# A change to a kernel

A Trainium2 kernel in raw Bass. Each change is traced through the code before it is run; then its result is given, and at the end why.

## The inputs

From the reference program:

~~~python
kernel_name = 'mk_gps_d1_gnn_r8_17e58e'
~~~

The reference program's inputs, by name, type and shape:

~~~text
x: float32 [1250, 512]
src: int32 [21250]
dst: int32 [21250]
edge_weight: float32 [21250]
L0_gnn_Wm: float32 [512, 256]
L0_gnn_bm: float32 [256]
L0_gnn_W1: float32 [512, 128]
L0_gnn_b1: float32 [128]
L0_gnn_gamma: float32 [128]
L0_gnn_beta: float32 [128]
L0_gnn_W2: float32 [128, 512]
L0_gnn_b2: float32 [512]
L0_mix_Wq: float32 [512, 512]
L0_mix_bq: float32 [512]
L0_mix_Wk: float32 [512, 512]
L0_mix_bk: float32 [512]
L0_mix_Wv: float32 [512, 512]
L0_mix_bv: float32 [512]
L0_mix_Wp: float32 [512, 512]
L0_mix_bp: float32 [512]
L0_ffn_Ws: float32 [512, 8]
L0_ffn_bs: float32 [8]
L0_ffn_W1: float32 [8, 512, 256]
L0_ffn_b1: float32 [8, 256]
L0_ffn_W2: float32 [8, 256, 512]
L0_ffn_b2: float32 [8, 512]
~~~

## The kernel

This version passes the check below. Parts that the changes do not touch are left out, as marked.

~~~python
from contextlib import ExitStack
import numpy as np
import concourse.bass as bass
import concourse.mybir as mybir
F32 = mybir.dt.float32
# ... lines 6 to 12 stand in the diff
X = mybir.AxisListType.X
N, D, NE = 1250, 512, 21250
TP, NT = 125, 10
KD = D // 128
H, DH = 8, 64
MD, GH = D // 2, D // 4
E, F = 8, 256
KF = F // 128
EC = NE // TP
CH = 128
NC = (N + E * (CH - 1)) // CH
RING = 8
PADID = 2000
W_ROW = D + 4
R_P, R_RS, R_NM = D, D + 1, D + 2
LN_EPS = 1e-5
WIN = 250
NW = N // WIN
AW = WIN + 1
NB = NT * NW
LC = 20
NL = -(-EC // LC)
NBH = NB // 2
# ... lines 36 to 49 stand in the diff
BW2 = 2 * AW
NBK = NB // 2
RESET_AT = 511
HALF = 112
# ... lines 54 to 56 left out
DT = 6
CONSTS, CW = {}, 0
for _n, _w in (("ident", 128), ("ones", 128), ("cols", WIN), ("buck", NB), ("chunks", 2), ("trash", 1),
# ... lines 60 to 63 left out
for _n, _w in (("before", 128), ("buck", 2 * NB), ("cols", WIN), ("ones", 128)):
# ... lines 65 to 79 left out
REGION = 41184
WN = 3 * D
WP = WN + MD
PAIRS = NCH // 2
# ... lines 84 to 89 stand in the diff
            return ctx.enter_context(nc.sbuf_tensor(name, shape, dt))
        def sem(name):
            return ctx.enter_context(nc.semaphore(name))
        slots = nc.dram_tensor("slots", [SLOTS, RW], F32).ap()
        x1_rows = nc.dram_tensor("x1_rows", [N, W_ROW], F32).ap()
        cst = sb("cst", [128, CW])
        hlf = sb("hlf", [128, HW], F16)
# ... lines 97 to 108 left out
        def bias(name):
# ... lines 110 to 115 left out
        before, zero_col = half("before"), half("before")[:, 0:1]
        base = (nc.sbuf_usable_end - 4 * REGION) // 32 * 32
        def place(name, col, shape, dt=F32):
            return nc.alloc_sbuf_tensor_at(name, shape, dt, offset=base + 4 * col)
# ... lines 120 to 130 left out
        wp_hi = place("wp_hi", 34264, [128, KD, D], F32R)
        wp_lo = place("wp_lo", 36312, [128, KD, D], F32R)
        qT = place("qT", 0, [128, KD, N])
        ao = k_sb
# ... lines 135 to 141 stand in the diff
        lot_tmp = place("lot_tmp", E0 + 5376, [TP, LC])
        bucket = place("bucket", E0 + 5400, [TP, NL * LC], F16)
        src_i = place("src_i", E0 + 5496, [TP, EC], I32)
        dst_i = place("dst_i", E0 + 5672, [TP, EC], I32)
        d_hi = place("d_hi", E0 + 5848, [TP, EC], I32)
        wraw = place("wraw", E0 + 6496, [TP, EC])
# ... lines 148 to 157 stand in the diff
        adj = place("adj", 0, [TP, NB * AW + SPARE * BW2])
        adjw = adj[:, 0:NB * AW].rearrange("p (t w n) -> p t w n", t=NT, w=NW)
        adjT_hi = place("adjT_hi", 13560, [TP, NT, N], F32R)
# ... lines 161 to 179 stand in the diff
        hid = place("hid", 26568, [TP, 2, 2, GH])
        hidT = place("hidT", 27080, [128, 2, WIN])
        upd = place("upd", 27584, [TP, 2, D])
        x2T = place("x2T", 28608, [128, 2, KD, TP])
# ... lines 184 to 188 left out
        row_hot = place("row_hot", 25136, [TP, NT, CH], F16)
        chunk_tag = place("chunk_tag", 25776, [TP, NT, NC], F16)
        rec_c = rec_all[:, 0:RING * W_ROW].rearrange("p (r n) -> p r n", r=RING)
        h_sb = place("h_sb", 25864, [128, 2, F])
        hT = place("hT", 26376, [128, 2, KF, CH])
        hT_hi = place("hT_hi", 26888, [128, 2, KF, CH], F32R)
        hT_lo = place("hT_lo", 27400, [128, 2, KF, CH], F32R)
# ... lines 196 to 204 left out
        top = sb("top", [TP, 4])
# ... lines 206 to 222 left out
        rs = sb("rs", [TP, NT])
        rse = sb("rse", [TP, NT])
# ... lines 225 to 245 left out
        bank = [banks[:, i, :] for i in range(8)]
# ... lines 247 to 267 left out
        ld_const, ld_half, ld_edge, ld_w, ld_bias, ld_small, ld_fold = (
            sem("ld_const"), sem("ld_half"), sem("ld_edge"), sem("ld_w"), sem("ld_bias"), sem("ld_small"),
            sem("ld_fold"))
        ld_x = [sem("ld_x0"), sem("ld_x1")]
        ld_wp, ld_w1, ld_b2, ld_bias2 = sem("ld_wp"), sem("ld_w1"), sem("ld_b2"), sem("ld_bias2")
        ld_wm = [sem(f"ld_wm{i}") for i in range(3)]
        ld_w2k = [sem(f"ld_w2k{i}") for i in range(4)]
        ld_rec = [sem(f"ld_rec{r}") for r in range(RING)]
# ... lines 276 to 283 stand in the diff
        pick_ok, lot_ok = sem("pick_ok"), sem("lot_ok")
        fold_ps, fold_hi, fold_ok = sem("fold_ps"), sem("fold_hi"), sem("fold_ok")
        w_hi_ok, w_lo_ok, xT_lo_ok, wp_hi_ok, wp_lo_ok, aoT_lo_ok = (
            sem("w_hi_ok"), sem("w_lo_ok"), sem("xT_lo_ok"), sem("wp_hi_ok"), sem("wp_lo_ok"), sem("aoT_lo_ok"))
        sum_ok, var_ok, std_ok, rstd_ok, xn_ok, xT_ps, xT_ok = (
            sem("sum_ok"), sem("var_ok"), sem("std_ok"), sem("rstd_ok"), sem("xn_ok"), sem("xT_ps"), sem("xT_ok"))
        q_ps, k_ps, v_ps, m_ps = sem("q_ps"), sem("k_ps"), sem("v_ps"), sem("m_ps")
        q_got, k_got, v_ok, m_ok = sem("q_got"), sem("k_got"), sem("v_ok"), sem("m_ok")
        top_ok, exp_ok, soft_ok, qT_ps, qT_ok, ctx_ps, ctx_ok, ctxd_zero = (
            sem("top_ok"), sem("exp_ok"), sem("soft_ok"), sem("qT_ps"), sem("qT_ok"), sem("ctx_ps"), sem("ctx_ok"),
            sem("ctxd_zero"))
        row_ps, row_ok = sem("row_ps"), sem("row_ok")
# ... lines 296 to 305 stand in the diff
        hidi_ok, comb_ok = sem("hidi_ok"), sem("comb_ok")
        hid_ps, hidc_ok, hn_ps, hvar_ok, hstd_ok, hn_ok, hT_ps, hidT_ok, upd_ps, upd_ok, relu_ok, x1_ok = (
            sem("hid_ps"), sem("hidc_ok"), sem("hn_ps"), sem("hvar_ok"), sem("hstd_ok"), sem("hn_ok"), sem("hT_ps"),
            sem("hidT_ok"), sem("upd_ps"), sem("upd_ok"), sem("relu_ok"), sem("x1_ok"))
        var2_ok, std2_ok, x2T_ps, x2T_ok, log_ps, log_ok, lexp_ok, route_ok, route_ps = (
            sem("var2_ok"), sem("std2_ok"), sem("x2T_ps"), sem("x2T_ok"), sem("log_ps"),
            sem("log_ok"), sem("lexp_ok"), sem("route_ok"), sem("route_ps"))
        fac_ok, fac_st, id_ok, exp_of = (
            sem("fac_ok"), sem("fac_st"), sem("id_ok"), sem("exp_of"))
        w2_hi_ok, w2_lo_ok, hT_hi_ok, hT_lo_ok = (
            sem("w2_hi_ok"), sem("w2_lo_ok"), sem("hT_hi_ok"), sem("hT_lo_ok"))
        xs_ok, xsT_ps, xsT_ok, h_ps, h_ok, hc_ps, gelu_ok, y_ps, y_ok, o_ok = (
            sem("xs_ok"), sem("xsT_ps"), sem("xsT_ok"), sem("h_ps"), sem("h_ok"), sem("hc_ps"), sem("gelu_ok"),
            sem("y_ps"), sem("y_ok"), sem("o_ok"))
        v_step = sem("v_step")
# ... lines 321 to 326 left out
        def ctx_copies(copy, h):
            s = slice(64 * h, 64 * h + 64)
            got = bank[7][s, 0:387].rearrange("p (k n) -> p k n", k=3)
# ... lines 330 to 335 left out
        def _(sp):
# ... lines 337 to 343 left out
            sp.wait_ge(zeros_set, 1)
            slots_v = slots.rearrange("(p a n) k -> p a (n k)", p=128, a=6)
            sp.dma_start(slots_v, zeros[:, :].unsqueeze(1).to_broadcast([128, 6, 72])).then_inc(slot_zero, 16)
# ... lines 347 to 361 left out
            sp.wait_ge(slot_st, 16 * P0)
            sp.dma_start(got[:, :, :], slots.rearrange("(p c) k -> p c k", p=128)).then_inc(ld_got, 16)
            sp.wait_ge(sort_hot, PCOLS // 2)
            sp.wait_ge(sort_act, PCOLS // 2)
# ... lines 366 to 373 left out
                split(sp, lambda a, b: x1_rows[t * TP + a:t * TP + b, 0:D], lambda a, b: rec[a:b, t, :], x1_st)
            sp.wait_ge(fac_ok, 1)
            sp.dma_start(x1_rows.rearrange("(t p) n -> p t n", p=TP)[:, :, D:W_ROW],
                         factors[:, :, :]).then_inc(fac_st, 16)
# ... lines 378 to 385 stand in the diff
                    pool.wait_ge(lot_ok, i + 1)
                for c in range(a, min(b, P0)):
                    pool.indirect_dma_start(slots, bass.IndirectOffsetOnAxis(ap=row_i[:, c:c + 1], axis=0),
                                            record[:, c, :], None).then_inc(slot_st, 16)
# ... lines 390 to 411 left out
        def _(pe):
            pe.wait_ge(ld_const, 16)
            pe.wait_ge(ld_half, 16)
            pe.wait_ge(top_col, 1)
            pe.transpose(bank[3][0:1, 0:TP], top[:, 0:1], ident[0:TP, 0:TP]).then_inc(top_row, 1)
# ... lines 417 to 423 left out
            pe.wait_ge(top_col, 2)
            pe.matmul(bank[4][0:TP, 0:1], ones[0:1, 0:TP], top[0:1, 2:3], start=True, stop=True).then_inc(top_row, 1)
# ... lines 426 to 429 left out
            pe.wait_ge(top_sb, 1)
# ... lines 431 to 478 left out
            def context(t):
# ... lines 480 to 488 left out
                for k in range(KD):
                    kk = k_sb[:, r, k * 128:(k + 1) * 128]
                    first, last = t == 0 and k == 0, t == NT - 1
                    mm = pe.matmul(ctx_at(k), kk, v_sb[:, r, k, :], start=first or (t == 0 and k == 3), stop=last,
                                   skip_group_check=True)
# ... lines 494 to 563 left out
            pe.wait_ge(mix_ok, NT)
            pe.wait_ge(col_ok, 1)
            for n in range(PCOLS // 2):
                pe.wait_ge(sort_hot, n + 1)
# ... lines 568 to 577 stand in the diff
                pe.matmul(bank[IDLE_IN][:, 0:WIN], ident, const("cols"), start=True, stop=True)
            in_at = [pe.alloc_register(f"in_at{i}") for i in range(BATCH)]
            new_at = [pe.alloc_register(f"new_at{i}") for i in range(HB)]
            def read_in(c):
                h = 0 if c + BATCH <= TP else 1
                n = min(BATCH, NCH - c)
                pe.load(in_at[0:n], at_i[h:h + 1, c - h * HALF:c - h * HALF + n])
            def read_new(p):
                n = min(HB, PAIRS - p)
                pe.load(new_at[0:n], at_i[2:3, p:p + n])
            read_new(0)
            for p in range(PAIRS):
# ... lines 590 to 595 left out
                if p >= 3:
                    pe.wait_ge(win_ok, p - 2)
                pe.matmul(flat_banks[:, bass.ds(at_new, 1)], before, zero_col, start=True, stop=False,
                          skip_group_check=True)
# ... lines 600 to 607 stand in the diff
                        mm = pe.matmul(flat_banks[:, bass.ds(at_in, AW)], s_hot[:, n % DB, i, q, :, j],
                                       d_hot[:, n % DB, q, :, j], start=False, stop=(i == WT - 1), skip_group_check=True)
                mm.then_inc(chunk_ps, 1)
            def adj_turn(t, part_):
# ... lines 612 to 619 left out
            def inward(t):
                for w in range(NW):
                    mm = pe.matmul(hid_at(w), msg[:, t, GH:MD], adjw[:, t, w, 0:WIN], start=(t == 0),
                                   stop=(t == NT - 1), skip_group_check=True)
# ... lines 624 to 626 left out
            pe.wait_ge(win_ok, PAIRS)
# ... lines 628 to 683 left out
            def both(step, w):
# ... lines 685 to 773 left out
        def _(dve):
            steps = [0]
            def own_step(ins):
                ins.then_inc(v_step, 1)
                steps[0] += 1
                dve.wait_ge(v_step, steps[0])
# ... lines 780 to 784 left out
            dve.scalar_tensor_tensor(bucket[:, 0:EC], s_hi[:, :], float(NW), d_hi[:, :], ALU.mult, ALU.add)
            dve.memset(bucket[:, EC:NL * LC], -1.0)
            dve.wait_ge(ld_w, 32)
            own_step(dve.tensor_reduce(top[:, 0:1], wraw[:, :], X, ALU.max))
            dve.engine_nop().then_inc(top_col, 1)
            dve.wait_ge(ld_half, 16)
            for i, b in enumerate(MARKED):
                a = MARKED[i - 1] if i else 0
                for n in range(a, b):
                    shape = [TP, NB, LC // 2, 2]
                    last = dve.tensor_tensor(hot[:, n, :, :].rearrange("p b (c j) -> p b c j", j=2),
                                             bucket[:, n * LC:n * LC + LC].rearrange("p (c j) -> p c j", j=2).unsqueeze(1)
                                             .to_broadcast(shape),
                                             half("buck")[0:TP, :].rearrange("p (b j) -> p b j", j=2).unsqueeze(2)
                                             .to_broadcast(shape), ALU.is_equal)
                last.then_inc(hot_ok, 1)
                if i == 0:
# ... lines 802 to 809 stand in the diff
            dve.tensor_reduce(upto[:, :].rearrange("p (a b) -> p a b", a=2),
                              banks[:, 1:3, 0:NBH * LC].rearrange("p a (b c) -> p a b c", c=LC), X, ALU.add).then_inc(count_ok, 1)
            dve.memset(prs[:, 2, :], 0.0)
            dve.wait_ge(top_row, 2)
            dve.tensor_copy(top[:, 3:4], bank[4][0:TP, 0:1]).then_inc(top_sb, 1)
            dve.wait_ge(total_ps, 1)
            own_step(dve.tensor_scalar(pr_i[:, 0, :], bank[3][0:TP, 256:256 + NB], float(CH - 1), None, ALU.add))
            own_step(dve.tensor_scalar(pr_i[:, 1, :], pr_i[:, 0, :], CH.bit_length() - 1, None,
# ... lines 818 to 820 left out
            own_step(dve.tensor_tensor(prs[:, 2, :], prs[:, 1, :], prs[:, 0, :], ALU.subtract))
            dve.wait_ge(count_ok, 1)
            own_step(dve.scalar_tensor_tensor(level[:, :], prs[:, 2, :], float(CH), upto[0:TP, :], ALU.mult, ALU.add))
            def pick(i):
# ... lines 825 to 837 left out
                with nc.allow_low_precision(reason="whole numbers up to SLOTS, one of them not zero"):
# ... lines 839 to 841 left out
                own_step(dve.tensor_scalar(slot_i[:, a:b], slot_i[:, a:b], 1.0, None, ALU.subtract))
            def finish_lot(i):
                a, b = LOTS[i]
                own_step(dve.tensor_scalar(s_hi[:, a:b], slot_i[:, a:b], CH.bit_length() - 1, None,
                                           ALU.logical_shift_right))
                own_step(dve.tensor_scalar(lot_tmp[:, 0:b - a], s_hi[:, a:b], -float(SLOTS - 1), None, ALU.mult))
                dve.scalar_tensor_tensor(row_i[:, a:b], slot_i[:, a:b], float(NCH), lot_tmp[:, 0:b - a], ALU.mult,
# ... lines 849 to 863 stand in the diff
                return dve.bn_stats(stat[:, t, :], rec[:, t, 0:D])
            pick(0)
            finish_lot(0)
            for t in range(DT):
                last = norm_stats(t)
            own_step(last)
            def chunk_tables():
                own_step(dve.tensor_copy(pr_i[:, 0, :], prs[:, 1, :]))
                dve.tensor_scalar(pr_i[:, 1, 0:NBK], pr_i[:, 0, 1:NB:2], 1, None, ALU.logical_shift_right)
                own_step(dve.tensor_scalar(pr_i[:, 1, NBK:NB], pr_i[:, 0, 1:NB:2], 1, None, ALU.subtract))
                own_step(dve.tensor_scalar(pr_i[:, 1, NBK:NB], pr_i[:, 1, NBK:NB], 1, None, ALU.logical_shift_right))
                own_step(dve.tensor_copy(prs[:, 2, :], pr_i[:, 1, :]))
                ends = prs[:, 1:2, :].to_broadcast([TP, 2, NB])
                chunks = const("chunks")[0:TP, :].unsqueeze(2).to_broadcast([TP, 2, NB])
                pair = const("chunks")[0:TP, 0:1].to_broadcast([TP, NB])
# ... lines 879 to 905 left out
            def low_part(i):
                dve.wait_ge(w_hi_ok, i + 1)
                a = i * D
                dve.tensor_tensor(w_lo[:, :, a:a + D], w_raw[:, :, a:a + D], w_hi[:, :, a:a + D],
                                  ALU.subtract).then_inc(w_lo_ok, 1)
            dve.wait_ge(fold_ps, 1)
            dve.tensor_copy(bias("m"), bank[4][0:TP, 0:MD]).then_inc(fold_ok, 1)
            dve.wait_ge(std_ok, 1)
            own_step(dve.reciprocal(rstd[:, :], std[:, :]))
            dve.scalar_tensor_tensor(nmr[:, :], mv[:, :, 0], -1.0, rstd[:, :], ALU.mult, ALU.mult).then_inc(rstd_ok, 1)
            low_part(0)
            def xT_split(t):
                dve.wait_ge(xT_ok, t + 1)
                dve.tensor_tensor(xT_lo[:, t % 2, :, :], bank[0][:, 0:KD * TP].rearrange("p (k n) -> p k n", k=KD),
                                  xT_hi[:, t % 2, :, :], ALU.subtract).then_inc(xT_lo_ok, 1)
# ... lines 921 to 923 left out
            for i in range(2):
                dve.wait_ge(fold_hi, i + 1)
                dve.tensor_tensor(w_lo[:, 2 * i:2 * i + 2, WN:WP], bank[(5, 7)[i]][:, :].rearrange("p (k n) -> p k n", k=2),
                                  w_hi[:, 2 * i:2 * i + 2, WN:WP], ALU.subtract).then_inc(fold_ok, 1)
            own_step(dve.memset(v_sb[:, :, :, 128:129], 1.0))
            dve.wait_ge(ld_bias, 16)
            for t in range(NT):
# ... lines 931 to 934 left out
                def top_of(i, b, a, ps, got_):
                    dve.wait_ge(ps, t + 1)
                    dve.tensor_tensor(a, bank[3 + i][0:TP, :], bias(b), ALU.add).then_inc(got_, 1)
# ... lines 938 to 957 left out
                dve.tensor_tensor(msg[:, t, :], bank[6][0:TP, 0:MD], bias("m"), ALU.add).then_inc(m_ok, 1)
                dve.wait_ge(exp_ok, 2 * t + 2)
                own_step(dve.reciprocal(hrec[:, :, :], hsum[:, :, :]))
                for i in range(2):
                    last = dve.tensor_tensor(heads[i], heads[i], hrec[:, i, :].unsqueeze(2).to_broadcast([TP, H, DH]),
                                             ALU.mult)
                last.then_inc(soft_ok, 1)
            dve.wait_ge(wp_hi_ok, 1)
            for k in range(KD):
                dve.tensor_tensor(wp_lo[:, k, :], wp_raw[:, k, :], wp_hi[:, k, :], ALU.subtract).then_inc(wp_lo_ok, 1)
# ... lines 968 to 972 left out
            def aoT_split(t):
                dve.wait_ge(aoT_ok, t + 1)
                dve.tensor_tensor(xT_lo[:, t % 2, :, :], bank[5 + t % 2][:, 0:KD * TP].rearrange("p (k n) -> p k n", k=KD),
                                  xT_hi[:, t % 2, :, :], ALU.subtract).then_inc(aoT_lo_ok, 1)
            def attend(t):
# ... lines 978 to 980 left out
                for hf in range(2):
                    last = dve.reciprocal(rden[:, hf, :, :], num_at(t, hf)[:, :, 128:130])
                own_step(last)
                for hf in range(2):
                    last = dve.tensor_tensor(
# ... lines 986 to 988 left out
                last.then_inc(num_used, 1)
# ... lines 990 to 996 left out
            def sort_places(n):
                if n == 0:
                    dve.wait_ge(m_ps, NT)
                    dve.wait_ge(col_ok, 1)
                if n >= 2:
                    dve.wait_ge(sort_hot, n - 1)
                    dve.wait_ge(sort_act, n - 1)
                dve.tensor_tensor(row_one[:, n % 2, :, :], col_2[0:TP, 0:CH, :], of_pair(at_2[:, 0, :], n, CH),
                                  ALU.is_equal).then_inc(sort_one, 1)
                if n >= RS:
                    dve.wait_ge(sort_ps, n - RS + 1)
                dve.tensor_tensor(chunk_1h[:, n % RS, :, :], col_2[0:TP, 0:NCH, :], of_pair(at_2[:, 1, :], n, NCH), ALU.is_equal)
            def sort_parts(n):
                shape = [TP, VD, CH, 2]
                dve.wait_ge(sort_one, n + 1)
                dve.tensor_tensor(row_1h[:, n % RS, 0:VD, :, :], row_one[:, n % 2, :, :].unsqueeze(1).to_broadcast(shape),
                                  sort_v[:, 0:VD, 2 * n:2 * n + 2].unsqueeze(2).to_broadcast(shape), ALU.mult).then_inc(sort_hot, 1)
            for t in range(NT):
                attend(t)
                if t == 0:
                    dve.wait_ge(row_ps, 1)
                    dve.wait_ge(ld_bias2, 16)
# ... lines 1019 to 1081 stand in the diff
            def turn_copy(n):
                t, part_ = n // 3, n % 3
                lo, hi = (0, 4, 8)[part_], (4, 8, 10)[part_]
                dve.wait_ge(turn_a, n + 1)
                dve.tensor_tensor(adjT_lo[t // 2][:, lo:hi, t % 2 * TP:(t % 2 + 1) * TP],
                                  turn_at(n)[0:TP, 0:(hi - lo) * TP].rearrange("p (j n) -> p j n", j=hi - lo),
                                  adjT_hi[:, lo:hi, t * TP:(t + 1) * TP], ALU.subtract).then_inc(turn_v, 1)
            def scale_in(t):
                a = msg[:, t:t + 2, GH:MD]
                dve.tensor_tensor(a, a, rinv[:, t:t + 2].unsqueeze(2).to_broadcast([TP, 2, GH]), ALU.mult).then_inc(in_ok, 1)
# ... lines 1092 to 1094 left out
            for t in range(NT):
# ... lines 1096 to 1099 left out
                if t == 5:
                    dve.wait_ge(out_split, 1)
                    dve.tensor_tensor(out_lo[:, :, 0:GH], msg[:, :, 0:GH], out_hi[:, :, :], ALU.subtract).then_inc(out_split, 1)
                last = dve.tensor_tensor(rec[:, t, :], rec[:, t, :], bias("p"), ALU.add)
            own_step(last)
            def hid_var(w):
                dve.wait_ge(hn_ps, w + 1)
                for i in range(2):
                    t = 2 * w + i
                    last = dve.tensor_scalar(comb[:, w % 2, i, :], bank[0][0:TP, (2 + i) * GH:(3 + i) * GH], rinv[:, t:t + 1], None,
# ... lines 1110 to 1114 left out
                for i in range(2):
                    last = dve.bn_stats(stat[:, 2 * w + i, :], comb[:, w % 2, i, :])
                own_step(last)
                for i in range(2):
                    last = dve.bn_aggr(mv[:, 2 * w + i, :], stat[:, 2 * w + i, :])
                last.then_inc(hvar_ok, 1)
            def hid_norm(w):
# ... lines 1122 to 1125 left out
                for i in range(2):
                    t = 2 * w + i
                    last = dve.tensor_scalar(hid[:, w % 2, i, :], comb[:, w % 2, i, :], mv[:, t, 0:1],
                                             rstd[:, t:t + 1], ALU.subtract, ALU.mult)
                last.then_inc(hn_ok, 1)
            def upd_bias(t):
# ... lines 1132 to 1134 left out
                dve.tensor_tensor(upd[:, t % 2, :], upd_at(t), bias("g2"), ALU.add).then_inc(upd_ok, 1)
# ... lines 1136 to 1181 left out
            dve.tensor_tensor(oh16[:, :, :], prefer, over_e(best[:, :]), ALU.is_equal).then_inc(route_ok, 1)
# ... lines 1183 to 1201 left out
            shape = [TP, NT, CH // 2, 2]
# ... lines 1203 to 1207 left out
            dve.tensor_tensor(chunk_tag[:, :, :], chunk_hot[:, :, :],
                              const("tag")[0:TP, :].unsqueeze(2).to_broadcast([TP, NT, NC]), ALU.mult).then_inc(route_ok, 1)
# ... lines 1210 to 1212 left out
            dve.tensor_scalar(own_i[:, :], ownf[:, :], float(E - 1), None, ALU.min).then_inc(exp_of, 1)
            dve.wait_ge(route_ps, 2)
            own_step(dve.tensor_scalar(idf[:, :], bank[6][:, 0:NC], -1.0, float(PADID), ALU.mult, ALU.add))
            dve.tensor_scalar(get_i[:, :], idf[:, :], float(N - 1), None, ALU.min).then_inc(id_ok, 1)
# ... lines 1217 to 1222 left out
            def finish(c):
# ... lines 1224 to 1230 left out
                dve.scalar_tensor_tensor(o_sb[:, c % 2, :], y_sb[:, c % 2, :],
                                         rec_c[:, c % RING, R_P:R_P + 1], rec_c[:, c % RING, 0:D], ALU.mult, ALU.add).then_inc(o_ok, 1)
            def hT_split(c):
                dve.wait_ge(hT_hi_ok, c + 1)
                dve.tensor_tensor(hT_lo[:, c % 2, :, :], hT[:, c % 2, :, :], hT_hi[:, c % 2, :, :],
                                  ALU.subtract).then_inc(hT_lo_ok, 1)
# ... lines 1237 to 1244 left out
                    h_copy(c + 1)
                dve.wait_ge(ld_rec[c % RING], 16 * (c // RING + 1))
                finish(c)
        @block.scalar
# ... lines 1249 to 1259 stand in the diff
            act.activation(x_sum[:, 1, :], x_sum[:, 0, :], ACT.Copy, scale=-1.0 / D).then_inc(sum_ok, 1)
            act.wait_ge(sum_ok, 3)
            for t in range(DT, NT):
                last = act.activation(q_sb[:, t - DT, :], rec[:, t, 0:D], ACT.Square, bias=x_sum[:, 1, t - DT:t - DT + 1],
                                      accum_out=x_sum[:, 2, t - DT:t - DT + 1])
            last.then_inc(sum_ok, 1)
            act.wait_ge(sum_ok, 4)
            act.activation(mv[:, DT:NT, 1], x_sum[:, 2, :], ACT.Copy, scale=1.0 / D).then_inc(var_ok, 1)
            def high_part(i):
                act.wait_ge(ld_wm[i], 16)
                a = i * D
                act.activation(w_hi[:, :, a:a + D], w_raw[:, :, a:a + D], ACT.Copy).then_inc(w_hi_ok, 1)
            high_part(0)
            act.wait_ge(var_ok, DT + 1)
            act.activation(std[:, :], mv[:, :, 1], ACT.Sqrt, bias=const("eps")[0:TP, :]).then_inc(std_ok, 1)
            act.wait_ge(rstd_ok, 1)
            def norm(t):
                if t >= 2:
                    act.wait_ge(xT_ps, t - 1)
                act.activation(xn[:, t % 2, :], rec[:, t, 0:D], ACT.Identity, bias=nmr[:, t:t + 1],
                               scale=rstd[:, t:t + 1]).then_inc(xn_ok, 1)
            norm(0)
            def x_copy(t):
# ... lines 1283 to 1285 left out
                act.activation(xT_hi[:, t % 2, :, :],
                               bank[0][:, 0:KD * TP].rearrange("p (k n) -> p k n", k=KD), ACT.Copy).then_inc(xT_ok, 1)
            def q_copy(t):
# ... lines 1289 to 1291 left out
                act.activation(qT[:, :, t * TP:(t + 1) * TP],
                               bank[1][:, 0:KD * TP].rearrange("p (k n) -> p k n", k=KD), ACT.Copy).then_inc(qT_ok, 1)
# ... lines 1294 to 1297 left out
            for i in range(2):
                act.wait_ge(fold_ps, i + 2)
                act.activation(w_hi[:, 2 * i:2 * i + 2, WN:WP], bank[(5, 7)[i]][:, :].rearrange("p (k n) -> p k n", k=2),
                               ACT.Copy).then_inc(fold_hi, 1)
            for t in range(NT):
                if t + 1 < NT:
                    x_copy(t + 1)
                for i, a in enumerate((q_sb[:, t, :], k_sb[:, t % 2, :])):
                    act.wait_ge(top_ok, 2 * t + i + 1)
                    for h in range(H):
                        ah = a[:, h * DH:(h + 1) * DH]
                        last = act.activation(ah, ah, ACT.Exp, bias=hmax[:, i, h:h + 1], accum_out=hsum[:, i, h:h + 1])
                    last.then_inc(exp_ok, 1)
                    if i == 0 and t + 2 < NT:
                        norm(t + 2)
                if t == NT - 2:
                    act.wait_ge(ld_wp, 32)
                    act.wait_ge(pick_ok, 5)
                    act.activation(wp_hi[:, :, :], wp_raw[:, :, :], ACT.Copy).then_inc(wp_hi_ok, 1)
# ... lines 1317 to 1319 left out
                act.activation(v_sb[:, t % 2, :, 0:128], bank[5][0:TP, :].rearrange("p (k n) -> p k n", k=KD),
                               ACT.Copy).then_inc(v_ok, 1)
# ... lines 1322 to 1326 left out
            ctx_copies(lambda dst, src: act.activation(dst, src, ACT.Copy), 1).then_inc(ctx_ok, 1)
            act.wait_ge(m_ps, NT)
            act.activation(col_2[:, :, :], half("cols").unsqueeze(2).to_broadcast([128, WIN, 2]), ACT.Copy).then_inc(col_ok, 1)
            def act_parts(n):
                act.wait_ge(sort_one, n + 1)
# ... lines 1332 to 1340 stand in the diff
                if t >= 2:
                    act.wait_ge(mix_ps, t - 1)
# ... lines 1343 to 1378 stand in the diff
                    read_at(from_at, 4, p)
                out_at = act.snap(from_at[p if p < HB // 2 else (p - HB // 2) % HB], min_val=512 * WB0, max_val=512 * IDLE_OUT)
                w = act.snap(to_win[p % HB], min_val=0, max_val=TRASH + (SPARE - 1) * BW2)
                act.wait_ge(chunk_ps, p + 1)
                if p >= SPARE:
                    act.wait_ge(win_ok, p - SPARE + 1)
                act.activation(adj[:, bass.ds(w, BW2)], flat_banks[0:TP, bass.ds(out_at, BW2)], ACT.Copy
                               ).then_inc(win_ok, 1)
            def turn_copy(n):
# ... lines 1388 to 1390 left out
                act.activation(adjT_hi[:, lo:hi, t * TP:(t + 1) * TP],
                               turn_at(n)[0:TP, 0:(hi - lo) * TP].rearrange("p (j n) -> p j n", j=hi - lo),
                               ACT.Copy).then_inc(turn_a, 1)
            for t in range(NT):
                for n in range(3 * t, 3 * t + 3):
                    turn_copy(n)
                if t == 4:
                    act.activation(out_hi[:, :, :], msg[:, :, 0:GH], ACT.Copy).then_inc(out_split, 1)
# ... lines 1399 to 1402 left out
            def hid_copy(w):
# ... lines 1404 to 1408 left out
                act.activation(hido[:, w % 2, :], hid_to(w), ACT.Copy).then_inc(hidc_ok, 1)
            def hid_std(w):
                act.wait_ge(hvar_ok, w + 1)
                act.activation(std[:, 2 * w:2 * w + 2], mv[:, 2 * w:2 * w + 2, 1], ACT.Sqrt,
                               bias=const("eps")[0:TP, :]).then_inc(hstd_ok, 1)
            def hid_relu(w):
# ... lines 1415 to 1417 left out
                act.activation(hidT[:, w % 2, :], bank[1][:, 0:WIN], ACT.Relu, bias=little("beta"),
                               scale=little("gamma")).then_inc(hidT_ok, 1)
            def relu(t):
                act.wait_ge(upd_ok, t + 1)
                act.activation(upd[:, t % 2, :], upd[:, t % 2, :], ACT.Relu, scale=valid[:, t:t + 1]).then_inc(relu_ok, 1)
            def x2_copy(t):
# ... lines 1424 to 1426 left out
                act.activation(x2T[:, t % 2, :, :],
                               x2_at(t)[:, 0:KD * TP].rearrange("p (k n) -> p k n", k=KD), ACT.Copy).then_inc(x2T_ok, 1)
            def w2_high(i):
                act.wait_ge(ld_w2k[i], 16)
                act.activation(piece(w2_hi, i), piece(w2_raw, i), ACT.Copy).then_inc(w2_hi_ok, 1)
            act.wait_ge(ld_small, 16)
            def both(step, w):
# ... lines 1434 to 1464 left out
            def xs_norm(c):
# ... lines 1466 to 1468 left out
                act.activation(xs[:, c % 2, :], rec_c[:, c % RING, 0:D], ACT.Identity, bias=rec_c[:, c % RING, R_NM:R_NM + 1],
                               scale=rec_c[:, c % RING, R_RS:R_RS + 1]).then_inc(xs_ok, 1)
# ... lines 1471 to 1476 left out
            def gelu(c):
# ... lines 1478 to 1481 left out
                for f in range(KF):
                    b1 = little("b1").rearrange("p (f e) -> p f e", f=KF)
                    act.activation(hT[:, c % 2, f, :], bank[2][:, f * CH:(f + 1) * CH], ACT.Gelu,
                                   bias=b1[:, f, bass.ds(e, 1)]).then_inc(gelu_ok, 1)
# ... lines 1486 to 1563 left out
~~~

## The check

Each version is built for the chip and then run in the instruction-level simulator with its race detector on. The run must end, and the outputs must be finite and agree with the reference within bounds. A version can fail by a data race, a semaphore race, a deadlock, NaN or inf, wrong values, a read of memory that it has not written, or a refusal by the build. The simulator fills memory that was never written with NaN and refuses most reads of bytes that still belong to an earlier tile. The race detector takes semaphore waits and drains, with what follows from them, as order. Queue order serves between TensorE's matmuls and transposes, except in the row-tile case below; on another engine it does not order a compute instruction's write after an earlier compute instruction's read, whatever the distance. It also counts as data races, when nothing orders them, two engines on one PSUM bank and 32-partition quadrant, reads included; two matmuls from different row tiles of one tiling mode into one bank and quadrant; and two Pool instructions in which different Q7 cores both read or both write the same 16 partitions, the cores being counted from each operand's start partition. A wait on an engine's compute instruction covers its earlier compute instructions. Most reads of SBUF or PSUM bytes last written under another tensor's name are refused, padding included.

## Change 1, to the kernel above

~~~diff
--- before.py
+++ after.py
@@ -6,7 +6,6 @@
 I32 = mybir.dt.int32
 I16 = mybir.dt.int16
 F16 = mybir.dt.float16
-BF16 = mybir.dt.bfloat16
 F32R = mybir.dt.float32r
 ALU = mybir.AluOpType
 ACT = mybir.ActivationFunctionType
@@ -36,14 +35,14 @@
 NCH = (NE + NB * (CH - 1)) // CH + 1
 SLOTS = NCH * CH
 RW = 2
-PCOLS = 52
-EARLY = 6
+PCOLS = 58
 P0 = EC - PCOLS
-RS, VT, VD = 6, 5, 3
+RS, VT, VD = 7, 4, 3
 DIV = 1049
 BATCH = 16
 HB = BATCH // 2
-WT = 3
+WT = 2
+E_UP, E_LEAST, E_ANY = 2.0 ** 15, 2.0 ** -24, 2.0 ** 100
 PB, DB = 4, 4
 WB0, WBANKS, IDLE_IN, IDLE_OUT = 2, 4, 6, 7
 TRASH, SPARE = NB * AW, 4
@@ -84,6 +83,10 @@
 BATCHES = [(i, i + PB) for i in range(0, PAIRS - PB, PB)] + [(PAIRS - PB, PAIRS - 2), (PAIRS - 2, PAIRS)]
 LOTS = [(i * LC, min(i * LC + LC, EC)) for i in range(NL)]
 MARKED = (3, 6, 8, 9)
+PLACED = {1: 0, 3: 1, 4: 2, 6: 3, 7: 4, 9: 5}
+PARTED = {2: 0, 3: 1, 5: 2, 6: 3, 8: 4}
+SCALED = {2: 0, 4: 1, 5: 2, 7: 3, 8: 4}
+EARLY = len(PLACED)
 def build(nc, x, edge_src, edge_dst, edge_w, consts, halves, biases, small, fold, wqkv, wp, bvt, w1f, w2f, b2f, out):
     with ExitStack() as ctx:
         def sb(name, shape, dt=F32):
@@ -135,7 +138,7 @@
         E0 = 34264
         hot = place("hot", E0, [TP, NL, NB, LC], F16)
         record = place("record", E0 + 4504, [TP, EC, RW])
-        record_b = record[:, :, :].bitcast(BF16)
+        record_h = record[:, :, :].bitcast(F16)
         s_hi = place("s_hi", E0 + 4848, [TP, EC], I32)
         slot_i = place("slot_i", E0 + 5024, [TP, EC], I32)
         row_i = place("row_i", E0 + 5200, [TP, EC], I32)
@@ -148,10 +151,11 @@
         run = place("run", E0 + 5496, [TP, NB, LC], I16)
         slot_p = place("slot_p", 31704, [TP, NB, LC], I16)
         of_b = place("of_b", 31200, [TP, 4, 2, NB])
-        at_2 = place("at_2", E0 + 5496, [TP, 2, PCOLS], BF16)
-        sort_v = place("sort_v", E0 + 5560, [TP, VD + 1, PCOLS], BF16)
-        sort_r = place("sort_r", E0 + 5664, [TP, PCOLS])
-        sort_f = place("sort_f", E0 + 5720, [TP, VT - VD, PCOLS])
+        w_least = place("w_least", E0 + 6024, [TP, EC])
+        w_up = place("w_up", E0 + 6200, [TP, EC])
+        at_2 = place("at_2", E0 + 5496, [TP, 2, PCOLS], F16)
+        sort_v = place("sort_v", E0 + 5568, [TP, VT, PCOLS], F16)
+        sort_f = place("sort_f", E0 + 5712, [TP, PCOLS])
         upto = place("upto", E0 + 6672, [128, NB])
         level = place("level", E0 + 6728, [TP, NB])
         zeros = place("zeros", E0 + 6784, [128, 72])
@@ -161,19 +165,17 @@
         adjT_lo = [place(f"adjT_lo{w}", c, [TP, NT, WIN], F32R) for w, c in enumerate((32216, 0, 2512, 5024, 7536))]
         out_hi = place("out_hi", 34720, [TP, NT, GH], F32R)
         out_lo = place("out_lo", 29656, [TP, NT, MD], F32R)
-        col_2 = place("col_2", 14560, [128, WIN, 2], BF16)
-        chunk_1h = place("chunk_1h", 14816, [TP, RS, NCH, 2], BF16)
-        row_one = place("row_one", 16112, [TP, 2, CH, 2], BF16)
-        row_1h = place("row_1h", 16368, [TP, RS, VT, CH, 2], BF16)
+        col_2 = place("col_2", 14560, [128, WIN, 2], F16)
+        chunk_1h = place("chunk_1h", 14816, [TP, RS, NCH, 2], F16)
+        row_one = place("row_one", 16328, [TP, 2, CH, 2], F16)
+        row_1h = place("row_1h", 16584, [TP, RS, VT, CH, 2], F16)
         got = place("got", 32216, [128, NCH, RW])
-        got_b = got[:, :, :].bitcast(BF16)
-        table = place("table", 32648, [128, NCH])
-        rest = place("rest", 33512, [128, NCH])
-        parts = place("parts", 33728, [128, 2 + WT, NCH], BF16)
-        low_f = place("low_f", 34272, [128, NCH])
-        d_hot = place("d_hot", 16064, [128, DB, PB, AW, 2], BF16)
-        s_one = place("s_one", 20088, [128, 2, PB, CH, 2], BF16)
-        s_hot = place("s_hot", 21112, [128, DB, WT, PB, CH, 2], BF16)
+        got_h = got[:, :, :].bitcast(F16)
+        keys = place("keys", 33728, [128, 2, NCH], F16)
+        parts = place("parts", 33944, [128, PAIRS // PB, WT, 2 * PB], F16)
+        d_hot = place("d_hot", 16064, [128, DB, PB, AW, 2], F16)
+        s_one = place("s_one", 20088, [128, 2, PB, CH, 2], F16)
+        s_hot = place("s_hot", 21112, [128, DB, WT, PB, CH, 2], F16)
         hidc = place("hidc", 26064, [128, 2, WIN])
         hido = place("hido", 40664, [128, 2, WIN])
         comb = place("comb", 36008, [TP, 2, 2, GH])
@@ -276,8 +278,9 @@
         ld_got = sem("ld_got")
         slot_zero, slot_st, x1_st = sem("slot_zero"), sem("slot_st"), sem("x1_st")
         out_st = [sem("out_st0"), sem("out_st1")]
-        zeros_set, top_col, top_row, top_sb, w_exp = (
-            sem("zeros_set"), sem("top_col"), sem("top_row"), sem("top_sb"), sem("w_exp"))
+        zeros_set, top_col, top_row, top_sb, w_exp, w_up_ok, w_hi16, w_lo16 = (
+            sem("zeros_set"), sem("top_col"), sem("top_row"), sem("top_sb"), sem("w_exp"), sem("w_up_ok"),
+            sem("w_hi16"), sem("w_lo16"))
         hot_ok, count_ps, count_ok, total_ps, own_ok, own_ps, at_ok = (
             sem("hot_ok"), sem("count_ps"), sem("count_ok"), sem("total_ps"), sem("own_ok"),
             sem("own_ps"), sem("at_ok"))
@@ -296,10 +299,9 @@
         num_ps, num_used, ao_ok, aoT_ps, aoT_ok, mix_ps, mix_ok = (
             sem("num_ps"), sem("num_used"), sem("ao_ok"), sem("aoT_ps"), sem("aoT_ok"), sem("mix_ps"), sem("mix_ok"))
         sort_one, sort_act = sem("sort_one"), sem("sort_act")
-        key_ok, sort_hot, sort_ps, table_ok, part_ok, rest_ok, col_ok, one_ok, batch_ok, chunk_ps, win_ok = (
-            sem("key_ok"), sem("sort_hot"), sem("sort_ps"), sem("table_ok"), sem("part_ok"), sem("rest_ok"),
-            sem("col_ok"), sem("one_ok"), sem("batch_ok"), sem("chunk_ps"), sem("win_ok"))
-        act_hot, low_ok = sem("act_hot"), sem("low_ok")
+        key_ok, sort_hot, sort_ps, part_ok, col_ok, one_ok, batch_ok, chunk_ps, win_ok = (
+            sem("key_ok"), sem("sort_hot"), sem("sort_ps"), sem("part_ok"), sem("col_ok"), sem("one_ok"),
+            sem("batch_ok"), sem("chunk_ps"), sem("win_ok"))
         rinv_ok, in_ok, in_ps, turn_ps, turn_a, turn_v, out_split = (
             sem("rinv_ok"), sem("in_ok"), sem("in_ps"), sem("turn_ps"), sem("turn_a"), sem("turn_v"),
             sem("out_split"))
@@ -378,8 +380,19 @@
         @block.gpsimd
         def _(pool):
             pool.memset(zeros[:, :], 0.0).then_inc(zeros_set, 1)
+            pool.wait_ge(w_exp, 1)
+            pool.tensor_scalar(w_least[:, :], wraw[:, :], E_ANY, E_LEAST, ALU.mult, ALU.min)
+            pool.tensor_scalar(wraw[:, :], wraw[:, :], E_UP, None, ALU.mult).then_inc(w_up_ok, 1)
+            pool.wait_ge(w_up_ok, 1)
+            pool.tensor_tensor(w_least[:, :], w_least[:, :], wraw[:, :], ALU.subtract).then_inc(w_up_ok, 1)
+            pool.wait_ge(w_up_ok, 2)
+            pool.tensor_scalar(w_least[:, :], w_least[:, :], 0.0, None, ALU.max).then_inc(w_up_ok, 1)
+            pool.wait_ge(w_up_ok, 3)
+            pool.tensor_tensor(w_up[:, :], wraw[:, :], w_least[:, :], ALU.add).then_inc(w_up_ok, 1)
+            pool.wait_ge(w_hi16, 1)
+            pool.tensor_tensor(record_h[:, :, 3], w_up[:, :], record_h[:, :, 2], ALU.subtract).then_inc(w_lo16, 1)
+            pool.wait_ge(w_lo16, 1)
             pool.wait_ge(slot_zero, 16)
-            pool.wait_ge(w_exp, 1)
             pool.wait_ge(key_ok, 2)
             for i, (a, b) in enumerate(LOTS):
                 if a < P0:
@@ -568,10 +581,9 @@
                 pe.wait_ge(sort_act, n + 1)
                 for j in range(2):
                     for v in range(VT):
-                        to = bank[1][:, v * NCH:(v + 1) * NCH] if v < 2 else bank[0][:, 0:NCH]
-                        mm = pe.matmul(to, row_1h[:, n % RS, v, :, j], chunk_1h[:, n % RS, :, j],
-                                       start=(n == 0 and j == 0 and v in (0, 2)),
-                                       stop=(n == PCOLS // 2 - 1 and j == 1 and v in (0, 1, VT - 1)), skip_group_check=True)
+                        mm = pe.matmul(bank[1 - v // 2][:, v % 2 * NCH:(v % 2 + 1) * NCH], row_1h[:, n % RS, v, :, j],
+                                       chunk_1h[:, n % RS, :, j], start=(n == 0 and j == 0 and v % 2 == 0),
+                                       stop=(n == PCOLS // 2 - 1 and j == 1), skip_group_check=True)
                 mm.then_inc(sort_ps, 1)
             pe.wait_ge(slot_st, 16 * P0)
             for _ in range(RUN_UP):
@@ -600,8 +612,6 @@
                 n, q = batch_of(p)
                 if p == BATCHES[n][0]:
                     pe.wait_ge(batch_ok, n + 1)
-                if q == PB - 1 and n >= 1:
-                    pe.wait_ge(act_hot, n)
                 for j in range(2):
                     at_in = pe.snap(in_at[(2 * p + j) % BATCH], min_val=512 * WB0, max_val=512 * (WB0 + WBANKS - 1) + AW)
                     for i in range(WT):
@@ -802,8 +812,8 @@
                     dve.wait_ge(top_row, 1)
                     own_step(dve.tensor_reduce(top[0:1, 1:2], bank[3][0:1, 0:TP], X, ALU.max))
                     dve.tensor_scalar(top[0:1, 2:3], top[0:1, 1:2], 0.0, -1.0, ALU.max, ALU.mult).then_inc(top_col, 1)
-            dve.scalar_tensor_tensor(record_b[:, :, 0], s_hi[:, :], -float(TP), src_i[:, :], ALU.mult, ALU.add).then_inc(key_ok, 1)
-            dve.scalar_tensor_tensor(record_b[:, :, 1], d_hi[:, :], -float(WIN), dst_i[:, :], ALU.mult, ALU.add).then_inc(key_ok, 1)
+            dve.scalar_tensor_tensor(record_h[:, :, 0], s_hi[:, :], -float(TP), src_i[:, :], ALU.mult, ALU.add).then_inc(key_ok, 1)
+            dve.scalar_tensor_tensor(record_h[:, :, 1], d_hi[:, :], -float(WIN), dst_i[:, :], ALU.mult, ALU.add).then_inc(key_ok, 1)
             dve.wait_ge(key_ok, 2)
             dve.memset(run[:, :, :], 0.0)
             dve.wait_ge(count_ps, 1)
@@ -849,15 +859,11 @@
                                          ALU.add).then_inc(lot_ok, 1)
             def sort_values():
                 dve.wait_ge(lot_ok, len(LOTS))
-                dve.wait_ge(w_exp, 1)
+                dve.wait_ge(w_lo16, 1)
                 dve.tensor_copy(at_2[:, 1, :], s_hi[:, P0:EC])
                 dve.scalar_tensor_tensor(at_2[:, 0, :], s_hi[:, P0:EC], -float(CH), slot_i[:, P0:EC], ALU.mult, ALU.add)
-                dve.tensor_copy(sort_v[:, 0:2, :], record_b[:, P0:EC, 0:2].rearrange("p c k -> p k c"))
-                own_step(dve.tensor_copy(sort_v[:, 2, :], record[:, P0:EC, 1]))
-                own_step(dve.tensor_tensor(sort_r[:, :], record[:, P0:EC, 1], sort_v[:, 2, :], ALU.subtract))
-                own_step(dve.tensor_copy(sort_v[:, 3, :], sort_r[:, :]))
-                dve.tensor_copy(sort_f[:, 0, :], sort_v[:, 3, :])
-                own_step(dve.tensor_tensor(sort_f[:, 1, :], sort_r[:, :], sort_v[:, 3, :], ALU.subtract))
+                dve.tensor_copy(sort_v[:, :, :], record_h[:, P0:EC, :].rearrange("p c k -> p k c"))
+                own_step(dve.tensor_copy(sort_f[:, :], record_h[:, P0:EC, VD]))
             def norm_stats(t):
                 if t % 5 == 0:
                     dve.wait_ge(ld_x[t // 5], 32)
@@ -1019,63 +1025,63 @@
                     dve.tensor_tensor(bias("p"), bias("p"), bank[6][0:TP, :], ALU.add).then_inc(row_ok, 1)
                 if t >= 1:
                     aoT_split(t - 1)
-                    if t % 2 == 1:
-                        sort_places(t // 2)
-                    else:
-                        sort_parts(t // 2 - 1)
+                    if t in PLACED:
+                        sort_places(PLACED[t])
+                    if t in PARTED:
+                        sort_parts(PARTED[t])
                 if t >= 2:
                     mix_add(t - 2)
             aoT_split(NT - 1)
-            sort_parts(4)
+            sort_parts(EARLY - 1)
             dve.wait_ge(num_ps, NT)
             dve.wait_ge(m_ps, NT)
             mix_add(NT - 2)
-            sort_places(5)
-            sort_parts(5)
+            sort_places(EARLY)
+            sort_parts(EARLY)
             mix_add(NT - 1)
-            for n in range(EARLY, PCOLS // 2):
+            for n in range(EARLY + 1, PCOLS // 2):
                 sort_places(n)
                 sort_parts(n)
             dve.wait_ge(sort_ps, PCOLS // 2)
             dve.memset(d_hot[:, :, :, WIN, :], 1.0)
             dve.wait_ge(ld_got, 16)
-            for k in range(2):
-                dve.tensor_tensor(parts[:, k, :], got_b[:, :, k], bank[1][:, k * NCH:(k + 1) * NCH], ALU.add)
-            dve.tensor_tensor(table[:, :], got[:, :, 1], bank[0][:, 0:NCH], ALU.add).then_inc(table_ok, 1)
-            dve.wait_ge(table_ok, 1)
+            dve.tensor_tensor(keys[:, :, :], got_h[:, :, 0:2].rearrange("p c k -> p k c"),
+                              bank[1][:, 0:2 * NCH].rearrange("p (k c) -> p k c", k=2), ALU.add).then_inc(part_ok, 1)
+            dve.tensor_tensor(parts[:, :, :, :].rearrange("p n i m -> p i n m"),
+                              got_h[:, :, 2:4].rearrange("p (n m) k -> p k n m", m=2 * PB),
+                              bank[0][:, 0:2 * NCH].rearrange("p (k n m) -> p k n m", k=2, m=2 * PB),
+                              ALU.add).then_inc(part_ok, 1)
+            dve.wait_ge(part_ok, 1)
             dve.wait_ge(col_ok, 1)
             for n, (p0, p1) in enumerate(BATCHES):
                 k, r = p1 - p0, n % DB
-                def values(i):
-                    return parts[:, i, 2 * p0:2 * p1].rearrange("p (a j) -> p a j", j=2).unsqueeze(2)
+                def of_keys(i):
+                    return keys[:, i, 2 * p0:2 * p1].rearrange("p (a j) -> p a j", j=2).unsqueeze(2)
                 if n >= 2:
                     dve.wait_ge(batch_ok, n - 1)
-                if n >= 3:
-                    dve.wait_ge(act_hot, min(n - 2, len(BATCHES) - 3))
                 dve.tensor_tensor(s_one[:, n % 2, 0:k, :, :], col_2[:, 0:CH, :].unsqueeze(1).to_broadcast([128, k, CH, 2]),
-                                  values(0).to_broadcast([128, k, CH, 2]), ALU.is_equal).then_inc(one_ok, 1)
-                if n == 0:
-                    dve.wait_ge(part_ok, 1)
-                    dve.tensor_tensor(rest[:, :], table[:, :], parts[:, 2, :], ALU.subtract).then_inc(rest_ok, 1)
+                                  of_keys(0).to_broadcast([128, k, CH, 2]), ALU.is_equal).then_inc(one_ok, 1)
                 if n >= DB:
                     dve.wait_ge(chunk_ps, BATCHES[n - DB][1])
                 dve.tensor_tensor(d_hot[:, r, 0:k, 0:WIN, :], col_2[:, :, :].unsqueeze(1).to_broadcast([128, k, WIN, 2]),
-                                  values(1).to_broadcast([128, k, WIN, 2]), ALU.is_equal)
+                                  of_keys(1).to_broadcast([128, k, WIN, 2]), ALU.is_equal)
                 if n == 0:
                     dve.wait_ge(part_ok, 2)
-                    dve.wait_ge(rest_ok, 1)
-                    own_step(dve.tensor_tensor(parts[:, 4, :], rest[:, :], parts[:, 3, :], ALU.subtract))
                 dve.wait_ge(one_ok, n + 1)
-                for i in range(WT):
-                    m = k - 1 if i == WT - 1 and k == PB and n >= 1 else k
-                    last = dve.tensor_tensor(s_hot[:, r, i, 0:m, :, :], s_one[:, n % 2, 0:m, :, :],
-                                             values(2 + i)[:, 0:m, :, :].to_broadcast([128, m, CH, 2]), ALU.mult)
+                both = parts[:, p0 // PB, :, :].rearrange("p i (a j) -> p i a j", j=2)
+                if k == PB:
+                    shape = [128, WT, PB, CH, 2]
+                    last = dve.tensor_tensor(s_hot[:, r, :, :, :, :], s_one[:, n % 2, :, :, :].unsqueeze(1).to_broadcast(shape),
+                                             both.unsqueeze(3).to_broadcast(shape), ALU.mult)
+                else:
+                    a = p0 % PB
+                    for i in range(WT):
+                        last = dve.tensor_tensor(s_hot[:, r, i, 0:k, :, :], s_one[:, n % 2, 0:k, :, :],
+                                                 both[:, i, a:a + k, :].unsqueeze(2).to_broadcast([128, k, CH, 2]), ALU.mult)
                 last.then_inc(batch_ok, 1)
-                if n == 0:
-                    dve.tensor_tensor(low_f[:, :], rest[:, :], parts[:, 3, :], ALU.subtract).then_inc(low_ok, 1)
             dve.wait_ge(win_ok, PAIRS)
             own_step(dve.tensor_reduce(rs[:, :], adjw[:, :, :, WIN], X, ALU.add))
-            own_step(dve.tensor_scalar(rse[:, :], rs[:, :], 1e-6, None, ALU.add))
+            own_step(dve.tensor_scalar(rse[:, :], rs[:, :], 1e-6 * E_UP, None, ALU.add))
             dve.reciprocal(rinv[:, :], rse[:, :]).then_inc(rinv_ok, 1)
             dve.tensor_scalar(valid[:, :], rs[:, :], 0.0, None, ALU.is_gt)
             dve.wait_ge(rinv_ok, 1)
@@ -1249,11 +1255,14 @@
         def _(act):
             act.wait_ge(ld_w, 32)
             act.wait_ge(top_sb, 1)
-            act.activation(record[:, :, 1], wraw[:, :], ACT.Exp, bias=top[:, 3:4]).then_inc(w_exp, 1)
+            act.activation(wraw[:, :], wraw[:, :], ACT.Exp, bias=top[:, 3:4]).then_inc(w_exp, 1)
             act.activation(std[:, 0:1], const("eps")[0:TP, :], ACT.Sqrt).then_inc(sum_ok, 1)
             act.wait_ge(ld_x[1], 32)
             for t in range(DT, NT):
                 last = act.activation(q_sb[:, t, :], rec[:, t, 0:D], ACT.Copy, accum_out=x_sum[:, 0, t - DT:t - DT + 1])
+                if t == DT + 1:
+                    act.wait_ge(w_up_ok, 4)
+                    act.activation(record_h[:, :, 2], w_up[:, :], ACT.Copy).then_inc(w_hi16, 1)
             last.then_inc(sum_ok, 1)
             act.wait_ge(sum_ok, 2)
             act.activation(mv[:, DT:NT, 0], x_sum[:, 0, :], ACT.Copy, scale=1.0 / D)
@@ -1332,9 +1341,8 @@
                 if n >= RS:
                     act.wait_ge(sort_ps, n - RS + 1)
                 for j in range(2):
-                    for v in range(VD, VT):
-                        last = act.activation(row_1h[:, n % RS, v, :, j], row_one[:, n % 2, :, j], ACT.Copy,
-                                              scale=sort_f[:, v - VD, 2 * n + j:2 * n + j + 1])
+                    last = act.activation(row_1h[:, n % RS, VD, :, j], row_one[:, n % 2, :, j], ACT.Copy,
+                                          scale=sort_f[:, 2 * n + j:2 * n + j + 1])
                 last.then_inc(sort_act, 1)
             for t in range(NT):
                 act.wait_ge(aoT_ps, t + 1)
@@ -1343,36 +1351,19 @@
                 act.activation(xT_hi[:, t % 2, :, :],
                                bank[5 + t % 2][:, 0:KD * TP].rearrange("p (k n) -> p k n", k=KD),
                                ACT.Copy).then_inc(aoT_ok, 1)
-                if t >= 2 and t % 2 == 0:
-                    act_parts(t // 2 - 1)
-            for n in range(NT // 2 - 1, PCOLS // 2):
+                if t in SCALED:
+                    act_parts(SCALED[t])
+            for n in range(len(SCALED), PCOLS // 2):
                 act_parts(n)
             act.wait_ge(at_ok, 1)
-            act.wait_ge(table_ok, 1)
-            act.activation(parts[:, 2, :], table[:, :], ACT.Copy).then_inc(part_ok, 1)
-            act.wait_ge(rest_ok, 1)
-            act.activation(parts[:, 3, :], rest[:, :], ACT.Copy).then_inc(part_ok, 1)
             act.wait_ge(mix_ok, NT)
             from_at = [act.alloc_register(f"from_at{i}") for i in range(HB)]
             to_win = [act.alloc_register(f"to_win{i}") for i in range(HB)]
             def read_at(regs, row, p):
                 n = min(HB, PAIRS - p)
                 act.load(regs[0:n], at_i[row:row + 1, p:p + n])
-            def low_hot(n):
-                c = 2 * BATCHES[n][1] - 2
-                act.wait_ge(one_ok, n + 1)
-                if n >= DB:
-                    act.wait_ge(chunk_ps, BATCHES[n - DB][1])
-                for j in range(2):
-                    last = act.activation(s_hot[:, n % DB, WT - 1, PB - 1, :, j], s_one[:, n % 2, PB - 1, :, j], ACT.Copy,
-                                          scale=low_f[:, c + j:c + j + 1])
-                last.then_inc(act_hot, 1)
             read_at(from_at, 4, 0)
             for p in range(PAIRS):
-                if p == 2:
-                    act.wait_ge(low_ok, 1)
-                if p % PB == 2 and p + PB < PAIRS - PB:
-                    low_hot(p // PB + 1)
                 if p % HB == 0:
                     read_at(to_win, 6, p)
                 if p % HB == HB // 2:
~~~

### Trace

1. Hunks in order.
   - Constants: BF16 goes, PCOLS 58, RS/VT/VD 7/4/3, WT 2, E_UP, E_LEAST and E_ANY added, and the PLACED, PARTED and SCALED tables with EARLY = 6.
   - Places: `record_h` as fp16, `w_least`, `w_up`, new `at_2`/`sort_v`/`sort_f`, fp16 one-hots, `keys` and `parts`.
   - Semaphores: `w_up_ok`, `w_hi16`, `w_lo16` added; `table_ok`, `rest_ok`, `act_hot`, `low_ok` removed.
   - Pool: a chain scaling `wraw` and building `w_least`, `w_up` and the low half in `record_h`.
   - PE: sort matmuls into banks 1 and 0; the `act_hot` wait removed.
   - DVE: fp16 keys, `sort_values`, new schedule, `keys`/`parts`, fused `s_hot`, 1e-6*E_UP.
   - ACT: Exp in place in `wraw`, high half, one part column per n, `low_hot` removed.

2. Sizes. NB = 50, EC = 170, NCH = (21250+6350)//128+1 = 216, PAIRS = 108, P0 = 112. In words from E0: `d_hi` ends at 6018 and `run` (2000 bytes) at 5996. `w_least` is 6024..6194, `w_up` 6200..6370, `wraw` 6496..6666, and `upto` starts at 6672, so these do not overlap. `at_2` takes 58 words (to 5554), `sort_v` 116 (5568..5684), `sort_f` 58 (5712..5770).

3. One-hots. `chunk_1h` is 7*216*2*2 = 6048 bytes = 1512 words, 14816..16328. `row_one` is 256 words to 16584, `row_1h` 3584 words to 20168. `s_one` from 20088 and `d_hot` from 16064 overlie these, but DVE writes them after `dve.wait_ge(sort_ps, PCOLS // 2)`, which is 29 and covers the PE reads. `s_hot` is 4096 words, 21112..25208. `keys` 33728..33944 and `parts` 33944..34160 are disjoint.

4. Do the sort accumulations share banks safely? v = 0,1 go to bank 1 and v = 2,3 to bank 0, columns 0..216 and 216..432, inside 512. `start` is set at n = 0, j = 0 for even v only. Odd v finds its bits cleared and overwrites, then accumulates, as the Trainium skill's PSUM page describes for two groups in one bank. This holds.

5. Early schedule, DVE against ACT. DVE t=1 places 0; t=3 places 1; t=4 places 2 and needs `sort_hot` 1 (t=2) and `sort_act` 1 (ACT t=2). t=6 places 3 and needs `sort_act` 2 (ACT t=4); t=7 places 4 and needs 3 (ACT t=5); t=9 places 5 and needs 4 (ACT t=7). After the loop, place 6 needs `sort_act` 5 (ACT t=8). ACT's `sort_one` waits 1..5 are met by DVE at t = 1, 3, 4, 6, 7. PE sorts only after `mix_ok` NT, yet place 6 < RS = 7 needs no `sort_ps`. Place 7 waits for `sort_ps` 1, after the last `mix_add`. No cycle appears.

6. Cross-engine weight chain. ACT waits `top_sb`, writes `wraw`, and incs `w_exp`. The DVE reduction that read `wraw` finished through `own_step` before `top_sb`. Pool waits `w_exp` 1; ACT waits `w_up_ok` 4 at t = 7 of its loop, then incs `w_hi16`; Pool waits that, writes `record_h[...,3]`, incs `w_lo16`, and waits on it before the stores. `sort_values` waits `w_lo16` 1. No deadlock, and every cross-engine read is covered.

7. The same chain within Pool, one instruction at a time:
   - P1: `pool.tensor_scalar(w_least[:, :], wraw[:, :], E_ANY, E_LEAST, ALU.mult, ALU.min)`, no increment.
   - P2: `pool.tensor_scalar(wraw[:, :], wraw[:, :], E_UP, None, ALU.mult).then_inc(w_up_ok, 1)`.
   - Then `pool.wait_ge(w_up_ok, 1)` and P3, the subtraction.
   
   P3's read of both results is covered, since a wait on P2 covers P1. What orders P2's write of `wraw` after P1's read of the same 125 partitions, 680 bytes each? The last wait before both is `pool.wait_ge(w_exp, 1)`, and nothing stands between P1 and P2. The check says queue order on an engine other than TensorE does not order a write after an earlier read. The wait at 1 comes after P2, too late. Two places in the surrounding code respect this rule: `sort_places` waits for its own engine's `sort_hot` before rewriting `row_one`, and the batch loop waits `batch_ok` before rewriting `s_one`. The pair P1/P2 is an unordered write after read.

8. Is the rest of the Pool chain ordered? P4 rewrites `w_least` after `w_up_ok` 2, P5 reads it after 3, and the low half waits `w_hi16`, which follows `w_up_ok` 4. All ordered; only P1/P2 stands open.

9. Values. exp is at most about 1, so times 2^15 it stays below 65504. `w_up` is max(w*2^15, 2^-24) for positive w and 0 for zero. High plus low fp16 leaves a small error. `rse` scales its 1e-6 by E_UP and `rinv` undoes the scale. Keys below 250 are exact in fp16. Values look sound.

10. Batches. There are 26 full ones (p0 = 0..100), then (104,106) with a = 0 and (106,108) with a = 2, both at parts index 26, inside 27. `parts` is written by the second increment of `part_ok`, waited as 2 at n = 0. `s_hot` slot reuse waits `chunk_ps` at n >= 4 before `d_hot`, and that wait also precedes `s_hot`. The removed `act_hot` waits served ACT's reads of `s_one` and writes of `s_hot` in `low_hot`, which are gone too.

11. Is the fused multiply legal with shape [128, 2, 4, 128, 2]? In `both` the i step of 8 equals four a steps of 2, so those dims merge into 8 by step 2. `s_one` is a repeat of 2 over 1024 contiguous elements, and the output is one contiguous run of 2048. Each operand alone fits three free dims. Whether the builder folds them is not in the printed lines; some risk of refusal remains.

12. Weighing. The Pool write of `wraw` right behind the unwaited Pool read of `wraw` needs no special timing for the detector to report it, and it comes very early in the run. The schedule, places and values close. The remaining alternative is a build refusal in the fused multiply, which has no printed line against it. The forecast is a data race on `wraw`.

Verdict before the run: it fails with a data race (chance of passing: 13 in 100).

### Result

The version passed the check. It also gave the right result on a Trainium2 chip.

## Why change 1 passed

A near version was refused by the build:

~~~text
ValueError: I-209: Engine Pool is invalid for TensorScalarPtr instruction. Must be DVE. A scalar_tensor_tensor runs only on the Vector engine (DVE), and the compiler refuses the program. Use nc.vector.scalar_tensor_tensor
  line 1546, in kernel: build(nc, out=out, **args)
  line 380, in build: @block.gpsimd
  line 386, in _: pool.scalar_tensor_tensor(w_up[:, :], wraw[:, :], E_UP, w_least[:, :], ALU.mult, ALU.max).then_inc(w_up_ok, 1)
~~~

From that version to this one:

~~~diff
--- before.py
+++ after.py
@@ -382,7 +382,12 @@
             pool.memset(zeros[:, :], 0.0).then_inc(zeros_set, 1)
             pool.wait_ge(w_exp, 1)
-            pool.tensor_scalar(w_least[:, :], wraw[:, :], E_ANY, E_LEAST, ALU.mult, ALU.min).then_inc(w_up_ok, 1)
+            pool.tensor_scalar(w_least[:, :], wraw[:, :], E_ANY, E_LEAST, ALU.mult, ALU.min)
+            pool.tensor_scalar(wraw[:, :], wraw[:, :], E_UP, None, ALU.mult).then_inc(w_up_ok, 1)
             pool.wait_ge(w_up_ok, 1)
-            pool.scalar_tensor_tensor(w_up[:, :], wraw[:, :], E_UP, w_least[:, :], ALU.mult, ALU.max).then_inc(w_up_ok, 1)
+            pool.tensor_tensor(w_least[:, :], w_least[:, :], wraw[:, :], ALU.subtract).then_inc(w_up_ok, 1)
+            pool.wait_ge(w_up_ok, 2)
+            pool.tensor_scalar(w_least[:, :], w_least[:, :], 0.0, None, ALU.max).then_inc(w_up_ok, 1)
+            pool.wait_ge(w_up_ok, 3)
+            pool.tensor_tensor(w_up[:, :], wraw[:, :], w_least[:, :], ALU.add).then_inc(w_up_ok, 1)
             pool.wait_ge(w_hi16, 1)
             pool.tensor_tensor(record_h[:, :, 3], w_up[:, :], record_h[:, :, 2], ALU.subtract).then_inc(w_lo16, 1)
@@ -1253,9 +1258,10 @@
             act.activation(wraw[:, :], wraw[:, :], ACT.Exp, bias=top[:, 3:4]).then_inc(w_exp, 1)
             act.activation(std[:, 0:1], const("eps")[0:TP, :], ACT.Sqrt).then_inc(sum_ok, 1)
-            act.wait_ge(w_up_ok, 2)
-            act.activation(record_h[:, :, 2], w_up[:, :], ACT.Copy).then_inc(w_hi16, 1)
             act.wait_ge(ld_x[1], 32)
             for t in range(DT, NT):
                 last = act.activation(q_sb[:, t, :], rec[:, t, 0:D], ACT.Copy, accum_out=x_sum[:, 0, t - DT:t - DT + 1])
+                if t == DT + 1:
+                    act.wait_ge(w_up_ok, 4)
+                    act.activation(record_h[:, :, 2], w_up[:, :], ACT.Copy).then_inc(w_hi16, 1)
             last.then_inc(sum_ok, 1)
             act.wait_ge(sum_ok, 2)
~~~

The build refused the near version at `pool.scalar_tensor_tensor(w_up[:, :], wraw[:, :], E_UP, w_least[:, :], ALU.mult, ALU.max)`: that instruction runs only on DVE. The rule comes from the message. This version keeps to `tensor_scalar` and `tensor_tensor` on Pool. With w' = w·E_UP, it computes w' + max(least − w', 0), which is max(w', least).

The rewrite scales `wraw` in place directly behind the unwaited read `pool.tensor_scalar(w_least[:, :], wraw[:, :], E_ANY, E_LEAST, ALU.mult, ALU.min)`. Both instructions cover the same TP partitions from the same start, so each Q7 core overwrites only bytes that it read itself. The Trainium skill's GPSIMD page says a core starts the next instruction once it finishes its share of the last. That is a likely reason this pair did no harm on the chip; the results name no pair and do not say why the race detector let it pass, and the check's plain sentence about writes after reads sits badly with the pass. The dependent steps are closed by `pool.wait_ge(w_up_ok, 1)`, then 2 and 3.

ACT's wait moved from 2 to 4 and so stands behind the final `w_up` write. In the near version, as printed, only one Pool increment precedes the line that gives the second, so 2 was right there.

The trace in hindsight. The forecast went wrong over the pair in step 7. It called the read of `wraw` and its in-place scaling "an unordered write after read" from the check's general sentence. It assumed that the race detector reports this Pool pair, and the pass shows that it does not. `w_least[:, :]` and `wraw[:, :]` are both [TP, EC] from the same start partition, and the skill describes each core finishing its share before going on. The check's own Pool clause speaks of different cores. Neither fact lifted the charge before the run, and the printed sentence supported it. Step 8's remark that P1/P2 "stands open" is right in that no wait or drain stands between the two. Step 12's claim that the detector would report the pair on any timing is false, and so is the forecast drawn from it.

Step 11 left a refusal of the fused multiply open; the build accepted it. No step asked whether each new Pool instruction is legal on Pool, which is where the near version failed. The sizes in step 3 and the schedule in step 5 recount correctly.

To carry over. When arithmetic moves to Pool, check that each instruction kind may run there. For an in-place Pool write behind a Pool read of the same bytes, put a wait or an explicit drain between them; that this pair passed without one does not show that equal start partitions, and so the same cores, order it.
